# A change to a kernel

A Trainium2 kernel in raw Bass. Each change is traced through the code before it is run; then its result is given, and at the end why.

## The inputs

From the reference program:

~~~python
kernel_name = 'mk_prb_d1_jaxref_r4_476f96'
~~~

The reference program's inputs, by name, type and shape:

~~~text
L0_attn_u: float32 [1, 2048, 512]
L0_attn_in_proj_w: float32 [2320, 512]
L0_attn_conv_w: float32 [1280, 4]
L0_attn_conv_b: float32 [1280]
L0_attn_dt_bias: float32 [16]
L0_attn_A_log: float32 [16]
L0_attn_D_skip: float32 [16]
L0_attn_norm_w: float32 [1024]
L0_attn_out_proj_w: float32 [512, 1024]
L0_ffn_w_gate_router: float32 [8, 512]
L0_ffn_w_gate_proj: float32 [8, 192, 512]
L0_ffn_w_up_proj: float32 [8, 192, 512]
L0_ffn_w_down_proj: float32 [8, 512, 192]
~~~

## The kernel

This version passes the check below. Parts that the changes do not touch are left out, as marked.

~~~python
from contextlib import ExitStack
import concourse.bass as bass
from concourse import mybir
ALU = mybir.AluOpType
ACT = mybir.ActivationFunctionType
AX = mybir.AxisListType
F32 = mybir.dt.float32
F32R = mybir.dt.float32r
BF16 = mybir.dt.bfloat16
U32 = mybir.dt.uint32
I32 = mybir.dt.int32
P = 128
TOKENS, D = 2048, 512
KD = D // P
INNER, STATE, HEADS, HD, TAPS = 1024, 128, 16, 64, 4
XB = INNER // P
CB = XB + 2
E, F = 8, 192
FH = F // 2
T = TOKENS // P
G = T // 2
GT = 2 * P
C = HEADS + E
J = 2 * T + E
# ... lines 25 to 31 left out
class Area:
    def __init__(self, nc, start, end):
        self.nc, self.at, self.end = nc, start, end
    def __call__(self, name, shape, dt=F32):
        size = SIZES[dt]
        for n in shape[1:]:
            size *= n
        at, self.at = self.at, self.at + (size + 31) // 32 * 32
        assert self.at <= self.end, (name, self.at, self.end)
        return self.nc.alloc_sbuf_tensor_at(name, shape, dt, offset=at)
def block(nc, x, w_in, w_dtr, w_out, conv_w, conv_b, dt_bias, a_log, d_skip, norm_w,
          w_gu, w_down, ident_in, tri_in, stri_in, row_in, part_in, out):
    ctx = ExitStack()
    with ctx:
        def sem(name):
            return ctx.enter_context(nc.semaphore(name))
# ... lines 48 to 50 left out
        xth_d = dram("xth_d", (G, P, KD, GT))
        xtl_d = dram("xtl_d", (G, P, KD, GT))
        cs_d = dram("cs_d", (T, HEADS, P))
        y_d = dram("y_d", (J * P, D))
        start = (nc.sbuf_base + 63) // 32 * 32
        top = nc.sbuf_usable_end // 32 * 32
        weights_size = E * (KD * 2 * F + 2 * D) * 2 * 4
        lasting = Area(nc, start, top)
        ident = lasting("ident", [P, P])
        tri = lasting("tri", [P, P])
        cs_tok = lasting("cs_tok", [P, T, HEADS])
        dt_tok = lasting("dt_tok", [P, T, HEADS])
        slot_u = lasting("slot_u", [P, 2, T], U32)
        prob = lasting("prob", [P, 2, T])
# ... lines 65 to 74 left out
        win_stage = Area(nc, lasting.at, top)("win_stage", [P, KD - 1, (CB + XB) * P])
        slice_size = (CB + XB) * P * 4
        stage_in = sem("stage_in")
        front_done = sem("front_done")
        with nc.Block() as engines:
            front_parts = front(nc, Area(nc, lasting.at, top - weights_size), sem, x, w_dtr, dt_bias, a_log,
                                w_gu, w_down, ident_in, tri_in, stri_in, row_in, part_in, xn_d, xth_d, xtl_d, cs_d,
                                ident, tri, cs_tok, dt_tok, slot_u, prob, idx, eidx, guh, gul, dh, dl, odd_stage, front_done)
            expert_parts = experts(nc, Area(nc, lasting.at + PRE * slice_size, top - weights_size), sem, w_in, win_stage, stage_in,
                                   xn_d, y_d, ident, idx, eidx, guh, gul, dh, dl, front_done)
            for name in ("sync", "gpsimd", "scalar", "vector", "tensor"):
                def both(eng, name=name):
                    front_parts[name](eng)
# ... lines 88 to 94 stand in the diff
def by_twos(eng, n, body):
    body(0, 0, 0)
    with eng.Fori(0, (n - 2) // 2) as i:
        body(i * 2 + 1, 1, i)
        body(i * 2 + 2, 0, i + 1)
    body(n - 1, 1, (n - 1) // 2)
def static(i, *values):
    return isinstance(i, int) and i in values
def front(nc, area, sem, x, w_dtr_in, dt_bias, a_log, w_gu, w_down, ident_in, tri_in, stri_in, row_in, part_in,
# ... lines 104 to 106 left out
        sb = area
# ... lines 108 to 110 left out
        part = sb("part", [P, 1])
# ... lines 112 to 125 left out
        over = Area(nc, area.at, area.end)
# ... lines 127 to 136 left out
        sums = [over(f"sums{i}", [P, T, E], BF16) for i in range(2)]
# ... lines 138 to 165 left out
        w_in = [sem(f"ew_in{i}") for i in range(2)]
        w_hi = sem("ew_hi")
        w_lo = sem("ew_lo")
# ... lines 169 to 215 left out
            def body(q, par, r):
                if not static(q, NQ - 1):
                    if not static(q, 0):
                        sp.wait_ge(xn_out, q * 16)
                    sp.dma_start(xin[1 - par][:, :, :], xr[q + 1]).then_inc(x_in[1 - par], 16)
                sp.wait_ge(xn_done, q + 1)
                sp.dma_start(xnr[q], xin[par][:, :, :]).then_inc(xn_out, 16)
                sp.wait_ge(lo_done, q * 2 + 2 + 2)
                sp.dma_start(xth_d[q], xth[par][:, :, :].bitcast(F32)).then_inc(xt_out[par], 16)
                sp.dma_start(xtl_d[q], xtl[par][:, :, :].bitcast(F32)).then_inc(xt_out[par], 16)
# ... lines 226 to 239 left out
            def body(q, par, r):
                pool.wait_ge(mv_done, q + 1)
                pool.tensor_tensor(rstd[:, :], veps[:, :], nhalf[:, :], ALU.pow).then_inc(rstd_done, 1)
                if not static(q, 0, NQ - 1):
                    pool.wait_ge(w_lo, q * 2)
                    pool.dma_start(gur[1 - par][:, :, :], w_gu[q + 1]).then_inc(w_in[1 - par], 16)
                    pool.dma_start(dr[1 - par][:, :, :], w_down[q + 1]).then_inc(w_in[1 - par], 16)
# ... lines 247 to 456 left out
            def body(q, par, r):
                pe.wait_ge(xn_done, q + 1)
                for j in range(2):
                    pe.wait_ge(lo_done, q * 2 + j + 1)
                    for k in range(KD):
                        tr = pe.transpose(pt[j][:, k, :], xin[par][:, j, k * P:(k + 1) * P], ident[:, :])
                    tr.then_inc(tr_done, 1)
                if not static(q, 0):
                    project(q - 1, 1 - par)
# ... lines 466 to 492 left out
def experts(nc, area, sem, w_in, win_stage, stage_in, xn_d, y_d, ident, idx, eidx, guh, gul, dh, dl, front_done):
    with ExitStack() as ctx:
        sb = area
# ... lines 496 to 513 left out
        xg_in = [sem(f"xg_in{i}") for i in range(2)]
        xtr = sem("xtr")
# ... lines 516 to 532 left out
            def body(j, par, r):
                sp.wait_ge(y_done, j + 1 + CR)
                sp.dma_start(y_t[j], yo[par][:, :]).then_inc(y_out[par], 16)
# ... lines 536 to 542 left out
            def body(j, par, r):
                pool.wait_ge(xtr, j + CR - 1) if not static(j, 0) else None
                pool.tensor_copy(ic[par][:, :], idx[:, bass.ds(j, 1)]).then_inc(ic_done, 1)
                pool.wait_ge(ic_done, j + 1)
                pool.sem_inc(ic_ready, 1)
                pool.indirect_dma_start(xg[par][:, :], None, xn_d,
                                        bass.IndirectOffsetOnAxis(ap=ic[par][:, 0:1], axis=0)).then_inc(xg_in[par], 16)
# ... lines 550 to 572 left out
        def vector(dve):
# ... lines 574 to 585 left out
            def body(j, par, r):
# ... lines 587 to 590 left out
                dve.wait_ge(htr, j) if not static(j, 0) else None
# ... lines 592 to 595 left out
                dve.tensor_tensor(hl[par][:, :, :], ph[par][:, :, :], hh[par][:, :, :].bitcast(F32),
                                  ALU.subtract).then_inc(h_lo, 1)
            low(0, 0)
            by_twos(dve, J, body)
        def tensor(pe):
            pe.sem_inc(xtr, CR)
            pe.sem_inc(down, CR)
            pe.wait_ge(front_done, 1)
            def turn(j, par, r):
                pe.wait_ge(xg_in[par], r * 16 + 16)
                pe.wait_ge(x_lo, j - 1 + CR) if not static(j, 0) else None
                for k in range(KD):
                    tr = pe.transpose(px[par][:, k, :], xg[par][:, k * P:(k + 1) * P], ident[:, :])
                tr.then_inc(xtr, 1)
            def of(ww, e, k):
                return ww[:, bass.ds(e, 1), k, :].rearrange("p e n -> p (e n)")
            def gate_up(j, par, e):
# ... lines 613 to 619 left out
                mm.then_inc(gu, 1)
            def down_product(j, par, e):
                pe.wait_ge(h_lo, j + 3)
                pe.wait_ge(y_done, j - 1 + CR) if not static(j, 0) else None
# ... lines 624 to 628 left out
                mm.then_inc(down, 1)
            def turn_hidden(j, par):
                pe.wait_ge(h_done, j + 3)
                pe.wait_ge(h_lo, j + 1)
                for k in range(2):
                    tr = pe.transpose(ph[par][:, k, :], h[:, k * FH:(k + 1) * FH], ident[:, :])
                tr.then_inc(htr, 1)
            def expert_of(j):
                return pe.value_load(eidx[0:1, bass.ds(j, 1)], min_val=0, max_val=E - 1)
            def body(j, par, r):
                gate_up(j, par, expert_of(j))
                if not static(j, J - 1):
                    turn(j + 1, 1 - par, r + par)
                if not static(j, 0):
                    down_product(j - 1, 1 - par, expert_of(j - 1))
                turn_hidden(j, par)
            turn(0, 0, 0)
# ... lines 646 to 663 stand in the diff
        conv_w = sb("conv_w", [P, CB, TAPS])
        conv_b = sb("conv_b", [P, CB])
        d_skip = sb("d_skip", [P, XB])
# ... lines 667 to 692 stand in the diff
        ya = [sb(f"ya{i}", [P, D]) for i in range(2)]
# ... lines 694 to 701 stand in the diff
        pk = pb("pk", [P, 4, P])
        po = pb("po", [P, D])
        w_in_s = [sem(f"w_in_s{k}") for k in range(PRE, KD)]
        w_hi = sem("w_hi")
        w_lo = sem("w_lo")
# ... lines 707 to 713 stand in the diff
        ya_in = [sem(f"ya_in{i}") for i in range(2)]
        sidx_done = sem("sidx_done")
        sidx_ready = sem("sidx_ready")
        pw_done = sem("pw_done")
        ra_done = sem("ra_done")
        in_full = sem("in_full")
        inx_free = sem("inx_free")
        tz_done = sem("tz_done")
        inz_free = sem("inz_free")
        halo = sem("halo")
        tap = sem("tap")
        ctap = sem("ctap")
        txd = sem("txd")
        xs_done = sem("xs_done")
        btr = sem("btr")
        btok_done = sem("btok_done")
        xtr = sem("xtr_m")
        xdt_done = sem("xdt_done")
        cst_done = sem("cst_done")
        dsub = sem("dsub")
        dec_done = sem("dec_done")
        seg = sem("seg")
        me = sem("me")
        e2_done = sem("e2_done")
        cbt = sem("cbt")
        cbm_done = sem("cbm_done")
        m_done = sem("m_done")
        xdd_done = sem("xdd_done")
        st = sem("st")
        yoff = sem("yoff")
        ydiag = sem("ydiag")
        ye = sem("ye")
        yd = sem("yd")
        cdec = sem("cdec")
        cadd = sem("cadd")
        yadd = sem("yadd")
        ygate = sem("ygate")
        ysqd = sem("ysqd")
# ... lines 752 to 754 left out
        var_done = sem("var_done")
        rstd_done = sem("rstd_done_m")
# ... lines 757 to 788 stand in the diff
                                 cs_d[t][half * XB:(half + 1) * XB, :].unsqueeze(0).broadcast_to([HD, XB, P])
                                 ).then_inc(e2_in, 16)
# ... lines 791 to 818 stand in the diff
        def _(pool):
            for s in (yadd, ygate, xdd_done, cdec, rstd_done):
                pool.sem_inc(s, CR)
# ... lines 822 to 849 stand in the diff
                                     ).then_inc(sidx_done, 1)
                    pool.wait_ge(sidx_done, t + 1)
                    pool.sem_inc(sidx_ready, 1)
# ... lines 853 to 862 stand in the diff
                    pool.tensor_tensor(y[:, :, :], y[:, :, :], e2[:, :, :], ALU.add).then_inc(yadd, 1)
                    pool.wait_ge(yadd, t + 1 + CR)
                    pool.wait_ge(inz_free, g * NZ + NZ + CR)
# ... lines 866 to 940 stand in the diff
            for s in (inx_free, btok_done, dec_done, me, e2_done, ysqd):
                act.sem_inc(s, CR)
# ... lines 943 to 980 stand in the diff
        def _(dve):
            for s in (inz_free, xs_done, xdt_done, cbm_done, m_done, ye, yd, cadd, var_done, o_done, ctap, res_done):
                dve.sem_inc(s, CR)
            dve.sem_inc(o_out, 16)
            dve.memset(ones[:, :], 1.0).then_inc(prep, 1)
            dve.memset(carry[:, :, :, :], 0.0).then_inc(prep, 1)
# ... lines 987 to 1016 stand in the diff
                        dve.tensor_tensor(
                            xdt[:, 4 * half:4 * half + 4, :, :],
                            pxb[half][:, :, :].rearrange("p b (a d) -> p b a d", a=2),
                            dt_tok[:, bass.ds(t, 1), :].rearrange("p t (a b) -> p (t b) a", a=2)
                            [:, 4 * half:4 * half + 4, :].unsqueeze(3).broadcast_to([P, 4, 2, HD]),
# ... lines 1022 to 1072 stand in the diff
                dve.wait_ge(o_out, t * 16 + 16)
# ... lines 1074 to 1088 stand in the diff
                for b in range(XB):
# ... lines 1090 to 1122 stand in the diff
                            cols = carry[:, 4 * half + b, :, :].rearrange("p a d -> p (a d)")
                            mm = pe.matmul(py[0][:, b, :], cols, xs[par][:, XB + 1, tok], start=True, stop=True)
                        mm.then_inc(yoff, 1)
                    def diag(half):
                        pe.wait_ge(yd, t * 2 + half + CR)
# ... lines 1128 to 1151 stand in the diff
    import concourse.bacc as bacc
    from concourse.bass_utils import run_bass_kernel_spmd as run
    a = {k: np.ascontiguousarray(v) for k, v in inputs.items()}
    w = a["L0_attn_in_proj_w"]
    zw, xw, dtw = w[:INNER], w[INNER:INNER + CB * P], w[INNER + CB * P:]
# ... lines 1157 to 1194 left out
~~~

## The check

Each version is built for the chip and then run in the instruction-level simulator with its race detector on. The run must end, and the outputs must be finite and agree with the reference within bounds. A version can fail by a data race, a semaphore race, a deadlock, NaN or inf, wrong values, a read of memory that it has not written, or a refusal by the build. The simulator fills memory that was never written with NaN and refuses most reads of bytes that still belong to an earlier tile.

## Change 1, to the kernel above

~~~diff
--- before.py
+++ after.py
@@ -88,7 +88,7 @@
                     expert_parts[name](eng)
                 {"sync": engines.sync, "gpsimd": engines.gpsimd, "scalar": engines.scalar,
                  "vector": engines.vector, "tensor": engines.tensor}[name](both)
-        mamba(nc, Area(nc, lasting.at + (KD - 1) * slice_size, top), win_stage, stage_in, sem, x, w_in, w_out, conv_w, conv_b, d_skip,
+        mamba(nc, Area(nc, lasting.at + (KD - 1) * slice_size, top), lasting.at, win_stage, stage_in, sem, x, w_in, w_out, conv_w, conv_b, d_skip,
               norm_w, xth_d, xtl_d, cs_d, y_d, ident, tri, cs_tok, dt_tok, slot_u, prob, out)
 PRE = 2
 CR = 1
@@ -646,18 +646,26 @@
             by_twos(pe, J, body)
             down_product(J - 1, 1, expert_of(J - 1))
         return {"sync": sync, "gpsimd": gpsimd, "scalar": scalar, "vector": vector, "tensor": tensor}
-def mamba(nc, area, win_stage, stage_in, sem, x, w_in, w_out_in, conv_w_in, conv_b_in, d_skip_in, norm_w_in,
+def mamba(nc, area, stage_at, win_stage, stage_in, sem, x, w_in, w_out_in, conv_w_in, conv_b_in, d_skip_in, norm_w_in,
           xth_d, xtl_d, cs_d, y_d, ident, tri, cs_tok, dt_tok, slot_u, prob, out):
     NX, NZ = CB // 2, XB // 2
-    NP = NX + NZ
-    PAIRS = ((0, 1, 2, 3, 4), (5, 6, 7, 8))
+    PAIRS = ((True, 0), (True, 1), (True, 2), (False, 0), (True, 3), (True, 4), (False, 1), (False, 2), (False, 3))
+    NP = len(PAIRS)
+    assert NP == NX + NZ
+    TAKEN = ((0, 1, 2, 3), (4, 5, 6, 7, 8))
     with ExitStack() as ctx:
         sb = area
         def pb(name, shape):
             return ctx.enter_context(nc.psum_tensor(name, shape, F32))
-        flat = win_stage[:, :, :].rearrange("p k n -> p (k n)")
-        sizes = (HEADS * P, INNER, INNER, INNER, INNER)
-        starts = [sum(sizes[:n]) for n in range(len(sizes))]
+        wlast = sb("wlast", [P, (CB + XB) * P])
+        wraw = [win_stage[:, k, :] for k in range(KD - 1)] + [wlast[:, :]]
+        over = Area(nc, stage_at, sb.at)
+        m = [over(f"m{i}", [P, HEADS, P]) for i in range(2)]
+        xdt = over("xdt", [P, XB, 2, HD])
+        xdd = over("xdd", [P, XB, 2, HD])
+        y = over("y", [P, XB, P])
+        ysq = over("ysq", [P, XB, P])
+        xl1 = over("xl1", [P, KD, GT], F32R)
         wh = sb("wh", [P, KD, (CB + XB) * P], F32R)
         wl = sb("wl", [P, KD, (CB + XB) * P], F32R)
         wo = sb("wo", [P, XB, D])
@@ -667,26 +675,20 @@
         norm_w = sb("norm_w", [P, XB])
         ones = sb("ones", [P, 1])
         nhalf = sb("nhalf1", [P, 1])
-        xh = sb("xh", [P, KD, GT], F32R)
-        xl = sb("xl", [P, KD, GT], F32R)
+        xh = [sb(f"xh{i}", [P, KD, GT], F32R) for i in range(2)]
+        xl = [sb("xl0", [P, KD, GT], F32R), xl1]
         HALO = TAPS - 1
         raw = sb("raw", [P, CB, HALO + GT])
         xs = [sb(f"xs{i}", [P, CB, GT]) for i in range(2)]
         zs = [sb(f"zs{i}", [P, XB, GT]) for i in range(2)]
         tx = [sb(f"tx{i}", [P, 2, GT]) for i in range(2)]
-        tz = [sb(f"tz{i}", [P, 2, GT]) for i in range(2)]
-        m = flat[:, starts[0]:starts[0] + HEADS * P].rearrange("p (h l) -> p h l", h=HEADS)
         e2 = sb("e2", [P, XB, P])
-        cst = sb("cst", [P, HEADS])
-        dec = sb("dec", [P, HEADS])
-        cd = sb("cd", [P, HEADS])
-        xdt = flat[:, starts[1]:starts[1] + INNER].rearrange("p (b a d) -> p b a d", b=XB, a=2)
-        xdd = flat[:, starts[2]:starts[2] + INNER].rearrange("p (b a d) -> p b a d", b=XB, a=2)
+        cst = [sb(f"cst{i}", [P, HEADS]) for i in range(2)]
+        dec = [sb(f"dec{i}", [P, HEADS]) for i in range(2)]
+        cd = [sb(f"cd{i}", [P, HEADS]) for i in range(2)]
         btok = sb("btok", [P, P])
         cbm = sb("cbm", [P, P])
         carry = sb("carry", [P, XB, 2, HD])
-        y = flat[:, starts[3]:starts[3] + INNER].rearrange("p (b l) -> p b l", b=XB)
-        ysq = flat[:, starts[4]:starts[4] + INNER].rearrange("p (b l) -> p b l", b=XB)
         var = sb("var", [P, 1])
         rstd = sb("rstdy", [P, 1])
         res = sb("res", [P, D])
@@ -694,8 +696,6 @@
         pwt = sb("pwt", [P, 2])
         sidx = sb("sidx", [P, 2], U32)
         o = sb("o", [P, D])
-        wlast = sb("wlast", [P, (CB + XB) * P])
-        wraw = [win_stage[:, k, :] for k in range(KD - 1)] + [wlast[:, :]]
         pi = [pb(f"pi{i}", [P, 2, GT]) for i in range(2)]
         pxb = [pb(f"pxb{i}", [P, 4, P]) for i in range(2)]
         py = [pb(f"py{i}", [P, 4, P]) for i in range(2)]
@@ -707,7 +707,7 @@
         c_in = sem("c_in")
         prep = sem("prep")
         nh_done = sem("nh_done_m")
-        xg_in = sem("xg_in")
+        xg_in = [sem(f"xt_in{i}") for i in range(2)]
         bc_in = sem("bc_in")
         e2_in = sem("e2_in")
         res_in = sem("res_in")
@@ -757,32 +757,24 @@
         res_done = sem("res_done")
         o_done = sem("o_done")
         o_out = sem("o_out")
-        CR = 1
         block = ctx.enter_context(nc.Block())
         out_t = out.rearrange("(t p) d -> t p d", p=P)
         x_t = x.rearrange("(t p) d -> t p d", p=P)
         def groups(eng, body):
-            body(0, 0)
-            with eng.Fori(0, (G - 2) // 2) as i:
-                body(i * 2 + 1, 1)
-                body(i * 2 + 2, 0)
-            body(G - 1, 1)
-        def is_last(g):
-            return isinstance(g, int) and g == G - 1
+            by_twos(eng, G, lambda g, par, r: body(g, par))
         @block.sync
         def _(sp):
             for k in range(PRE, KD):
                 sp.dma_start(wraw[k], w_in[:, k, :]).then_inc(w_in_s[k - PRE], 16)
-            sp.dma_start(wo[:, :, :], w_out_in).then_inc(c_in, 16)
             sp.dma_start(conv_w[:, :, :], conv_w_in).then_inc(c_in, 16)
             sp.dma_start(conv_b[:, :], conv_b_in).then_inc(c_in, 16)
             sp.dma_start(d_skip[:, :], d_skip_in).then_inc(c_in, 16)
             sp.dma_start(norm_w[:, :], norm_w_in).then_inc(c_in, 16)
-            def load_x(g):
-                sp.dma_start(xh[:, :, :].bitcast(F32), xth_d[g]).then_inc(xg_in, 16)
-                sp.dma_start(xl[:, :, :].bitcast(F32), xtl_d[g]).then_inc(xg_in, 16)
-            def load_decays(t):
-                sp.dma_start(m[:, :, :], cs_d[t].unsqueeze(0).broadcast_to([P, HEADS, P])).then_inc(bc_in, 16)
+            def load_x(g, par):
+                sp.dma_start(xh[par][:, :, :].bitcast(F32), xth_d[g]).then_inc(xg_in[par], 16)
+                sp.dma_start(xl[par][:, :, :].bitcast(F32), xtl_d[g]).then_inc(xg_in[par], 16)
+            def load_decays(t, c):
+                sp.dma_start(m[c][:, :, :], cs_d[t].unsqueeze(0).broadcast_to([P, HEADS, P])).then_inc(bc_in, 16)
             def load_decays2(t):
                 for half in range(2):
                     sp.dma_start(e2[half * HD:(half + 1) * HD, :, :],
@@ -791,28 +783,32 @@
             def store(t):
                 sp.wait_ge(o_done, t + 1 + CR)
                 sp.dma_start(out_t[t], o[:, :]).then_inc(o_out, 16)
-            load_x(0)
-            load_decays2(0)
-            sp.wait_ge(w_lo, KD - 1)
-            load_decays(0)
-            sp.wait_ge(in_full, NP + CR)
-            load_x(1)
+            load_x(0, 0)
+            sp.dma_start(wo[:, :, :], w_out_in).then_inc(c_in, 16)
+            sp.wait_ge(w_lo, KD)
+            load_decays(0, 0)
+            load_x(1, 1)
             def body(g, par):
                 for c in range(2):
                     t = g * 2 + c
-                    if c == 0 and not (isinstance(g, int) and g in (0, G - 1)):
+                    if not static(t, T - 1):
+                        sp.wait_ge(ydiag, t * 2 + CR)
+                        load_decays(t + 1, 1 - c)
+                    if c == 0 and not static(g, G - 2, G - 1):
                         sp.wait_ge(in_full, g * NP + NP + CR)
-                        load_x(g + 1)
-                    if not (isinstance(t, int) and t == 0):
+                        load_x(g + 2, par)
+                    sp.wait_ge(yadd, t + CR)
+                    load_decays2(t)
+                    if not static(t, 0):
                         store(t - 1)
                     sp.dma_start(res[:, :], x_t[t]).then_inc(res_in, 16)
-                    if is_last(g) and c == 1:
-                        continue
-                    sp.wait_ge(ydiag, t * 2 + 2 + CR)
-                    load_decays(t + 1)
-                    sp.wait_ge(yadd, t + 1 + CR)
-                    load_decays2(t + 1)
-            groups(sp, body)
+            body(0, 0)
+            body(1, 1)
+            with sp.Fori(0, (G - 4) // 2) as i:
+                body(i * 2 + 2, 0)
+                body(i * 2 + 3, 1)
+            body(G - 2, 0)
+            body(G - 1, 1)
             store(T - 1)
             sp.wait_ge(o_out, 16 * T + 16)
         @block.gpsimd
@@ -822,28 +818,29 @@
             pool.sem_inc(tree, 3)
             pool.memset(nhalf[:, :], -0.5).then_inc(nh_done, 1)
             pool.wait_ge(nh_done, 1)
-            def out_parts(t):
+            def sums(t):
                 pool.wait_ge(ysqd, t + 1 + CR)
                 pool.tensor_tensor(ysq[:, 0:4, :], ysq[:, 0:4, :], ysq[:, 4:8, :], ALU.add).then_inc(tree, 1)
                 pool.wait_ge(tree, t * 3 + 4)
                 pool.tensor_tensor(ysq[:, 0:2, :], ysq[:, 0:2, :], ysq[:, 2:4, :], ALU.add).then_inc(tree, 1)
                 pool.wait_ge(tree, t * 3 + 5)
                 pool.tensor_tensor(ysq[:, 0:1, :], ysq[:, 0:1, :], ysq[:, 1:2, :], ALU.add).then_inc(tree, 1)
+            def factor(t):
                 pool.wait_ge(var_done, t + 1 + CR)
                 pool.wait_ge(o_done, t + CR)
                 pool.tensor_tensor(rstd[:, :], var[:, :], nhalf[:, :], ALU.pow).then_inc(rstd_done, 1)
             def body(g, par):
                 for c in range(2):
                     t = g * 2 + c
-                    first = isinstance(t, int) and t == 0
+                    first = static(t, 0)
                     pool.wait_ge(xdt_done, t * 2 + 2 + CR)
                     pool.wait_ge(dec_done, t + 1 + CR)
                     pool.wait_ge(st, t + CR)
                     pool.tensor_tensor(xdd[:, :, :, :], xdt[:, :, :, :],
-                                       dec[:, :].rearrange("p (a b) -> p b a", a=2).unsqueeze(3)
+                                       dec[c][:, :].rearrange("p (a b) -> p b a", a=2).unsqueeze(3)
                                        .broadcast_to([P, XB, 2, HD]), ALU.mult).then_inc(xdd_done, 1)
                     if not first:
-                        out_parts(t - 1)
+                        sums(t - 1)
                     if not first:
                         pool.wait_ge(res_done, t + CR)
                     pool.tensor_copy(sidx[:, :], slot_u[:, :, bass.ds(t, 1)].rearrange("p k t -> p (k t)")
@@ -853,10 +850,12 @@
                     for n in range(2):
                         pool.indirect_dma_start(ya[n][:, :], None, y_d, bass.IndirectOffsetOnAxis(ap=sidx[:, n:n + 1], axis=0)
                                                 ).then_inc(ya_in[n], 16)
+                    if not first:
+                        factor(t - 1)
                     pool.wait_ge(yoff, t * 2 + 2 + CR)
                     pool.wait_ge(cadd, t * 2 + CR)
                     pool.tensor_tensor(carry[:, :, :, :], carry[:, :, :, :],
-                                       cd[:, :].rearrange("p (a b) -> p b a", a=2).unsqueeze(3)
+                                       cd[c][:, :].rearrange("p (a b) -> p b a", a=2).unsqueeze(3)
                                        .broadcast_to([P, XB, 2, HD]), ALU.mult).then_inc(cdec, 1)
                     pool.wait_ge(yd, t * 2 + 2 + CR)
                     pool.wait_ge(ye, t * 2 + 2 + CR)
@@ -866,75 +865,69 @@
                     pool.tensor_tensor(y[:, :, :], y[:, :, :], zs[par][:, :, c * P:(c + 1) * P],
                                        ALU.mult).then_inc(ygate, 1)
             groups(pool, body)
-            out_parts(T - 1)
-        def stage_x_act(act, g, i, par):
-            act.wait_ge(in_full, g * NP + i + 1 + CR)
-            if i == 0:
-                act.wait_ge(ctap, g * (3 * CB) + CR)
-                act.copy(raw[:, :, 0:HALO], raw[:, :, GT:GT + HALO]).then_inc(halo, 1)
-                act.wait_ge(halo, g + 1)
-            act.copy(raw[:, 2 * i:2 * i + 2, HALO:HALO + GT], pi[i % 2][:, :, :]).then_inc(inx_free, 1)
-            act.wait_ge(inx_free, g * NX + i + 1 + CR)
-            for b in (2 * i, 2 * i + 1):
-                act.activation(xs[par][:, b, :], raw[:, b, 0:GT], ACT.Identity, bias=conv_b[:, b:b + 1],
-                               scale=conv_w[:, b, 0:1]).then_inc(tap, 1)
-        def tanh_x_act(act, g, i, par):
-            act.wait_ge(ctap, g * (3 * CB) + 6 * i + 6 + CR)
-            act.wait_ge(xs_done, g * NX + i - 1 + CR) if i >= 2 or not (isinstance(g, int) and g == 0) else None
-            act.activation(tx[i % 2][:, :, :], xs[par][:, 2 * i:2 * i + 2, :], ACT.Tanh).then_inc(txd, 1)
-        def stage_z_act(act, g, i):
-            act.wait_ge(in_full, g * NP + i + 1 + CR)
-            j = i - NX
-            act.wait_ge(inz_free, g * NZ + j - 1 + CR) if j >= 2 or not (isinstance(g, int) and g == 0) else None
-            act.activation(tz[j % 2][:, :, :], pi[i % 2][:, :, :], ACT.Tanh, scale=0.5).then_inc(tz_done, 1)
-        def stage_act(act, g, i, par):
-            if i < NX:
-                stage_x_act(act, g, i, par)
+            sums(T - 1)
+            factor(T - 1)
+        def stage_act(act, g, n, par):
+            convolved, i = PAIRS[n]
+            act.wait_ge(in_full, g * NP + n + 1 + CR)
+            if convolved:
+                if i == 0:
+                    act.wait_ge(ctap, g * (3 * CB) + CR)
+                    act.copy(raw[:, :, 0:HALO], raw[:, :, GT:GT + HALO]).then_inc(halo, 1)
+                    act.wait_ge(halo, g + 1)
+                act.copy(raw[:, 2 * i:2 * i + 2, HALO:HALO + GT], pi[n % 2][:, :, :]).then_inc(inx_free, 1)
+                act.wait_ge(inx_free, g * NX + i + 1 + CR)
+                for b in (2 * i, 2 * i + 1):
+                    act.activation(xs[par][:, b, :], raw[:, b, 0:GT], ACT.Identity, bias=conv_b[:, b:b + 1],
+                                   scale=conv_w[:, b, 0:1]).then_inc(tap, 1)
             else:
-                stage_z_act(act, g, i)
-            if 1 <= i <= NX:
-                tanh_x_act(act, g, i - 1, par)
-        def stage_dve(dve, g, i, par):
-            if i < NX:
+                act.activation(zs[par][:, 2 * i:2 * i + 2, :], pi[n % 2][:, :, :], ACT.Tanh, scale=0.5
+                               ).then_inc(tz_done, 1)
+            convolved, i = PAIRS[n - 1]
+            if n and convolved:
+                act.wait_ge(ctap, g * (3 * CB) + 6 * i + 6 + CR)
+                if i >= 2 or not static(g, 0):
+                    act.wait_ge(xs_done, g * NX + i - 1 + CR)
+                act.activation(tx[i % 2][:, :, :], xs[par][:, 2 * i:2 * i + 2, :], ACT.Tanh).then_inc(txd, 1)
+        def stage_dve(dve, g, n, par):
+            convolved, i = PAIRS[n]
+            if convolved:
                 for k in range(1, TAPS):
                     for b in (2 * i, 2 * i + 1):
-                        n = 6 * i + 2 * (k - 1) + (b - 2 * i)
                         if k == 1:
                             dve.wait_ge(tap, g * CB + b + 1)
                         else:
-                            dve.wait_ge(ctap, g * (3 * CB) + n - 1 + CR)
+                            dve.wait_ge(ctap, g * (3 * CB) + 6 * i + 2 * (k - 1) + (b - 2 * i) - 1 + CR)
                         dve.scalar_tensor_tensor(out=xs[par][:, b, :], in0=raw[:, b, k:k + GT],
                                                  scalar=conv_w[:, b, k:k + 1], in1=xs[par][:, b, :],
                                                  op0=ALU.mult, op1=ALU.add).then_inc(ctap, 1)
             else:
-                j = i - NX
-                dve.wait_ge(tz_done, g * NZ + j + 1)
-                dve.scalar_tensor_tensor(out=zs[par][:, 2 * j:2 * j + 2, :], in0=tz[j % 2][:, :, :], scalar=1.0,
-                                         in1=pi[i % 2][:, :, :], op0=ALU.add, op1=ALU.mult).then_inc(inz_free, 1)
-            if 1 <= i <= NX:
-                j = i - 1
-                dve.wait_ge(txd, g * NX + j + 1)
-                dve.scalar_tensor_tensor(out=xs[par][:, 2 * j:2 * j + 2, :], in0=tx[j % 2][:, :, :], scalar=1.0,
-                                         in1=xs[par][:, 2 * j:2 * j + 2, :], op0=ALU.add,
+                dve.wait_ge(tz_done, g * NZ + i + 1)
+                zz = zs[par][:, 2 * i:2 * i + 2, :]
+                dve.scalar_tensor_tensor(out=zz, in0=zz, scalar=1.0, in1=pi[n % 2][:, :, :],
+                                         op0=ALU.add, op1=ALU.mult).then_inc(inz_free, 1)
+            convolved, i = PAIRS[n - 1]
+            if n and convolved:
+                dve.wait_ge(txd, g * NX + i + 1)
+                xx = xs[par][:, 2 * i:2 * i + 2, :]
+                dve.scalar_tensor_tensor(out=xx, in0=tx[i % 2][:, :, :], scalar=1.0, in1=xx, op0=ALU.add,
                                          op1=ALU.mult).then_inc(xs_done, 1)
-        def stage_pe(pe, g, i):
-            first = isinstance(g, int) and g == 0
-            if i == 0:
-                pe.wait_ge(xg_in, g * 32 + 32)
-            if i < 2:
-                if not first:
-                    pe.wait_ge(inz_free, g * NZ - (i == 1) + CR)
-            elif i - 2 < NX:
-                pe.wait_ge(inx_free, g * NX + i - 1 + CR)
-            else:
-                pe.wait_ge(inz_free, g * NZ + i - 2 - NX + 1 + CR)
+        def stage_pe(pe, g, n, par, r):
+            convolved, i = PAIRS[n]
+            if n == 0:
+                pe.wait_ge(xg_in[par], r * 32 + 32)
+            if n >= 2:
+                conv2, i2 = PAIRS[n - 2]
+                pe.wait_ge(inx_free, g * NX + i2 + 1 + CR) if conv2 else pe.wait_ge(inz_free, g * NZ + i2 + 1 + CR)
+            elif not static(g, 0):
+                pe.wait_ge(inz_free, g * NZ - n + CR)
             for h in range(2):
-                n = 0
-                cols = slice((2 * i + h) * P, (2 * i + h + 1) * P)
-                for ww, xx in ((wh, xh), (wl, xh), (wh, xl)):
+                at = (2 * i + h + (0 if convolved else CB)) * P
+                k3 = 0
+                for ww, xx in ((wh, xh[par]), (wl, xh[par]), (wh, xl[par])):
                     for k in range(KD):
-                        mm = pe.matmul(pi[i % 2][:, h, :], ww[:, k, cols], xx[:, k, :], start=n == 0, stop=n == 11)
-                        n += 1
+                        mm = pe.matmul(pi[n % 2][:, h, :], ww[:, k, at:at + P], xx[:, k, :], start=k3 == 0, stop=k3 == 11)
+                        k3 += 1
             mm.then_inc(in_full, 1)
         @block.scalar
         def _(act):
@@ -943,38 +936,55 @@
             for k in range(KD):
                 act.wait_ge(stage_in, 16 * PRE) if k < PRE else act.wait_ge(w_in_s[k - PRE], 16)
                 act.copy(wh[:, k, :], wraw[k]).then_inc(w_hi, 1)
-            act.wait_ge(prep, 5)
-            for i in range(NP):
-                stage_act(act, 0, i, 0)
+            act.wait_ge(prep, 4)
+            def decay_factors(t, c):
+                act.wait_ge(dsub, t + 1)
+                if not static(t, 0):
+                    act.wait_ge(cdec, t - 1 + CR)
+                act.activation(dec[c][:, :], dec[c][:, :], ACT.Exp)
+                act.activation(cd[c][:, :], m[c][:, :, P - 1], ACT.Exp).then_inc(dec_done, 1)
+                act.wait_ge(dec_done, t + 1 + CR)
+            def kernel_part(t, c, part, parts):
+                for h in range(HEADS * part // parts, HEADS * (part + 1) // parts):
+                    act.activation(m[c][:, h, :], m[c][:, h, :], ACT.Relu, bias=cst[c][:, h:h + 1],
+                                   scale=-1.0).then_inc(seg, 1)
+                if part == parts - 1:
+                    act.wait_ge(seg, t * HEADS + HEADS)
+                    act.activation(m[c][:, :, :], m[c][:, :, :], ACT.Exp, scale=-1.0).then_inc(me, 1)
             def square(t):
                 act.wait_ge(ygate, t + 1 + CR)
                 act.wait_ge(ss, t + CR)
                 act.activation(ysq[:, :, :], y[:, :, :], ACT.Square).then_inc(ysqd, 1)
+            for n in range(NP):
+                stage_act(act, 0, n, 0)
+                if n == 3:
+                    decay_factors(0, 0)
+                if n > 3:
+                    kernel_part(0, 0, n - 4, NP - 4)
             def body(g, par):
                 for c in range(2):
                     t = g * 2 + c
-                    first = isinstance(t, int) and t == 0
+                    taken = TAKEN[c] if not static(g, G - 1) else ()
+                    more = not static(t, T - 1)
                     act.wait_ge(btr, t + 1)
                     act.wait_ge(st, t + CR)
                     act.copy(btok[:, :], pk[:, 0, :]).then_inc(btok_done, 1)
-                    act.wait_ge(dsub, t + 1)
-                    act.wait_ge(xdd_done, t + CR)
-                    act.activation(dec[:, :], dec[:, :], ACT.Exp)
-                    act.wait_ge(cdec, t + CR)
-                    act.activation(cd[:, :], m[:, :, P - 1], ACT.Exp).then_inc(dec_done, 1)
+                    for n in taken[:1]:
+                        stage_act(act, g + 1, n, 1 - par)
                     act.wait_ge(e2_in, t * 32 + 32)
                     act.activation(e2[:, :, :], e2[:, :, :], ACT.Exp).then_inc(e2_done, 1)
-                    if not first:
+                    if more:
+                        decay_factors(t + 1, 1 - c)
+                        kernel_part(t + 1, 1 - c, 0, 4)
+                    if not static(t, 0):
                         square(t - 1)
-                    act.wait_ge(dec_done, t + 1 + CR)
-                    for h in range(HEADS):
-                        act.activation(m[:, h, :], m[:, h, :], ACT.Relu, bias=cst[:, h:h + 1],
-                                       scale=-1.0).then_inc(seg, 1)
-                    act.wait_ge(seg, t * HEADS + HEADS)
-                    act.activation(m[:, :, :], m[:, :, :], ACT.Exp, scale=-1.0).then_inc(me, 1)
-                    if not is_last(g):
-                        for i in PAIRS[c]:
-                            stage_act(act, g + 1, i, 1 - par)
+                    for part in range(1, 4):
+                        for n in taken[part:part + 1]:
+                            stage_act(act, g + 1, n, 1 - par)
+                        if more:
+                            kernel_part(t + 1, 1 - c, part, 4)
+                    for n in taken[4:]:
+                        stage_act(act, g + 1, n, 1 - par)
             groups(act, body)
             square(T - 1)
         @block.vector
@@ -987,30 +997,47 @@
             for k in range(KD):
                 dve.wait_ge(w_hi, k + 1)
                 dve.tensor_tensor(wl[:, k, :], wraw[k], wh[:, k, :].bitcast(F32), ALU.subtract).then_inc(w_lo, 1)
-            dve.memset(raw[:, :, :], 0.0).then_inc(prep, 1)
+            dve.memset(raw[:, :, GT:GT + HALO], 0.0).then_inc(prep, 1)
             dve.wait_ge(c_in, 80)
-            dve.tensor_scalar(conv_w[:, :, :], conv_w[:, :, :], 0.5, None, ALU.mult).then_inc(prep, 1)
+            dve.tensor_scalar(conv_w[:, :, :], conv_w[:, :, :], 0.5, None, ALU.mult)
             dve.tensor_scalar(conv_b[:, :], conv_b[:, :], 0.5, None, ALU.mult).then_inc(prep, 1)
+            def decay_differences(t, c):
+                dve.wait_ge(bc_in, t * 16 + 16)
+                if not static(t, 0):
+                    dve.wait_ge(me, t - 1 + CR)
+                    dve.wait_ge(xdd_done, t - 1 + CR)
+                dve.tensor_copy(cst[c][:, :], cs_tok[:, bass.ds(t, 1), :].rearrange("p t h -> p (t h)")
+                                ).then_inc(cst_done, 1)
+                dve.wait_ge(cst_done, t + 1)
+                dve.tensor_tensor(dec[c][:, :], m[c][:, :, P - 1], cst[c][:, :], ALU.subtract).then_inc(dsub, 1)
+            for n in range(NP):
+                stage_dve(dve, 0, n, 0)
+                if n == 1:
+                    decay_differences(0, 0)
             for b in range(XB):
                 ins = dve.tensor_scalar(wo[:, b, :], wo[:, b, :], norm_w[:, b:b + 1], 0.5, ALU.mult, ALU.mult)
             ins.then_inc(prep, 1)
-            for i in range(NP):
-                stage_dve(dve, 0, i, 0)
             def body(g, par):
                 for c in range(2):
                     t = g * 2 + c
                     tok = slice(c * P, (c + 1) * P)
-                    first = isinstance(t, int) and t == 0
-                    dve.wait_ge(bc_in, t * 16 + 16)
-                    dve.wait_ge(me, t + CR)
-                    dve.wait_ge(res_done, t + CR)
-                    dve.tensor_copy(pwt[:, :], prob[:, :, bass.ds(t, 1)].rearrange("p k t -> p (k t)")
-                                    ).then_inc(pw_done, 1)
-                    dve.tensor_copy(cst[:, :], cs_tok[:, bass.ds(t, 1), :].rearrange("p t h -> p (t h)")
-                                    ).then_inc(cst_done, 1)
-                    dve.wait_ge(cst_done, t + 1)
-                    dve.wait_ge(xdd_done, t + CR)
-                    dve.tensor_tensor(dec[:, :], m[:, :, P - 1], cst[:, :], ALU.subtract).then_inc(dsub, 1)
+                    first = static(t, 0)
+                    taken = TAKEN[c] if not static(g, G - 1) else ()
+                    def decayed(half):
+                        blocks = slice(4 * half, 4 * half + 4)
+                        dve.wait_ge(yoff, t * 2 + half + 1 + CR)
+                        dve.wait_ge(e2_done, t + 1 + CR)
+                        dve.tensor_tensor(e2[:, blocks, :], py[0][:, :, :], e2[:, blocks, :], ALU.mult).then_inc(ye, 1)
+                    def own(half):
+                        dve.wait_ge(ydiag, t * 2 + half + 1 + CR)
+                        if half == 0:
+                            dve.wait_ge(op, t + CR)
+                            dve.wait_ge(ysqd, t + CR)
+                        for b in range(4 * half, 4 * half + 4):
+                            ins = dve.scalar_tensor_tensor(
+                                out=y[:, b, :], in0=xs[par][:, b, tok], scalar=d_skip[:, b:b + 1],
+                                in1=py[1][:, b - 4 * half, :], op0=ALU.mult, op1=ALU.add)
+                        ins.then_inc(yd, 1)
                     dve.wait_ge(ydiag, t * 2 + CR)
                     for half in range(2):
                         dve.wait_ge(xtr, t * 2 + half + 1)
@@ -1022,51 +1049,50 @@
                             ALU.mult).then_inc(xdt_done, 1)
                     dve.wait_ge(cbt, t + 1)
                     dve.tensor_tensor(cbm[:, :], pk[:, 1, :], tri[:, :], ALU.mult).then_inc(cbm_done, 1)
-                    pairs = PAIRS[c] if not is_last(g) else ()
-                    for i in pairs[:2]:
-                        stage_dve(dve, g + 1, i, 1 - par)
                     dve.wait_ge(me, t + 1 + CR)
                     dve.wait_ge(cbm_done, t + 1 + CR)
-                    dve.tensor_tensor(m[:, :, :], m[:, :, :],
+                    dve.tensor_tensor(m[c][:, :, :], m[c][:, :, :],
                                       cbm[:, :].unsqueeze(1).broadcast_to([P, HEADS, P]), ALU.mult).then_inc(m_done, 1)
+                    if not static(t, T - 1):
+                        decay_differences(t + 1, 1 - c)
+                    for n in taken[:2]:
+                        stage_dve(dve, g + 1, n, 1 - par)
+                    if not first:
+                        variance(t - 1)
+                    decayed(0)
                     if not first:
                         finish(t - 1)
-                    dve.wait_ge(e2_done, t + 1 + CR)
-                    dve.wait_ge(pw_done, t + 1)
-                    dve.wait_ge(res_in, t * 16 + 16)
-                    dve.wait_ge(ya_in[0], t * 16 + 16)
-                    dve.scalar_tensor_tensor(out=res[:, :], in0=ya[0][:, :], scalar=pwt[:, 0:1], in1=res[:, :],
-                                             op0=ALU.mult, op1=ALU.add).then_inc(ra_done, 1)
-                    for half in range(2):
-                        blocks = slice(4 * half, 4 * half + 4)
-                        dve.wait_ge(yoff, t * 2 + half + 1 + CR)
-                        dve.tensor_tensor(e2[:, blocks, :], py[0][:, :, :], e2[:, blocks, :], ALU.mult).then_inc(ye, 1)
-                        dve.wait_ge(ydiag, t * 2 + half + 1 + CR)
-                        dve.wait_ge(op, t + CR)
-                        dve.wait_ge(ysqd, t + CR)
-                        for b in range(4 * half, 4 * half + 4):
-                            ins = dve.scalar_tensor_tensor(
-                                out=y[:, b, :], in0=xs[par][:, b, tok], scalar=d_skip[:, b:b + 1],
-                                in1=py[1][:, b - 4 * half, :], op0=ALU.mult, op1=ALU.add)
-                        ins.then_inc(yd, 1)
-                        if half == 0:
-                            for i in pairs[2:3]:
-                                stage_dve(dve, g + 1, i, 1 - par)
-                    dve.wait_ge(ra_done, t + 1)
-                    dve.wait_ge(ya_in[1], t * 16 + 16)
-                    dve.scalar_tensor_tensor(out=res[:, :], in0=ya[1][:, :], scalar=pwt[:, 1:2], in1=res[:, :],
-                                             op0=ALU.mult, op1=ALU.add).then_inc(res_done, 1)
+                    decayed(1)
+                    own(0)
+                    for n in taken[2:3]:
+                        stage_dve(dve, g + 1, n, 1 - par)
+                    own(1)
                     dve.wait_ge(cdec, t + 1 + CR)
                     for half in range(2):
                         dve.wait_ge(st, t + 1 + CR)
                         sl = carry[:, 4 * half:4 * half + 4, :, :].rearrange("p b a d -> p (b a d)")
                         dve.tensor_tensor(sl, pxb[half][:, :, :].rearrange("p b l -> p (b l)"), sl,
                                           ALU.add).then_inc(cadd, 1)
-                    for i in pairs[3:]:
-                        stage_dve(dve, g + 1, i, 1 - par)
-            def finish(t):
+                    for n in taken[3:4]:
+                        stage_dve(dve, g + 1, n, 1 - par)
+                    dve.wait_ge(res_done, t + CR)
+                    dve.tensor_copy(pwt[:, :], prob[:, :, bass.ds(t, 1)].rearrange("p k t -> p (k t)")
+                                    ).then_inc(pw_done, 1)
+                    dve.wait_ge(pw_done, t + 1)
+                    dve.wait_ge(res_in, t * 16 + 16)
+                    dve.wait_ge(ya_in[0], t * 16 + 16)
+                    dve.scalar_tensor_tensor(out=res[:, :], in0=ya[0][:, :], scalar=pwt[:, 0:1], in1=res[:, :],
+                                             op0=ALU.mult, op1=ALU.add).then_inc(ra_done, 1)
+                    dve.wait_ge(ra_done, t + 1)
+                    dve.wait_ge(ya_in[1], t * 16 + 16)
+                    dve.scalar_tensor_tensor(out=res[:, :], in0=ya[1][:, :], scalar=pwt[:, 1:2], in1=res[:, :],
+                                             op0=ALU.mult, op1=ALU.add).then_inc(res_done, 1)
+                    for n in taken[4:]:
+                        stage_dve(dve, g + 1, n, 1 - par)
+            def variance(t):
                 dve.wait_ge(ss, t + 1 + CR)
                 dve.tensor_scalar(var[:, :], pk[:, 2, 0:1], 0.25 / INNER, EPS, ALU.mult, ALU.add).then_inc(var_done, 1)
+            def finish(t):
                 dve.wait_ge(rstd_done, t + 1 + CR)
                 dve.wait_ge(op, t + 1 + CR)
                 dve.wait_ge(res_done, t + 1 + CR)
@@ -1074,15 +1100,16 @@
                 dve.scalar_tensor_tensor(out=o[:, :], in0=po[:, :], scalar=rstd[:, 0:1], in1=res[:, :],
                                          op0=ALU.mult, op1=ALU.add).then_inc(o_done, 1)
             groups(dve, body)
+            variance(T - 1)
             finish(T - 1)
         @block.tensor
         def _(pe):
             for s in (in_full, st, yoff, ydiag, op, ss):
                 pe.sem_inc(s, CR)
             pe.wait_ge(w_lo, KD)
-            for i in range(NP):
-                stage_pe(pe, 0, i)
-            pe.wait_ge(prep, 6)
+            for n in range(NP):
+                stage_pe(pe, 0, n, 0, 0)
+            pe.wait_ge(prep, 5)
             def project(t):
                 pe.wait_ge(ygate, t + 1 + CR)
                 pe.wait_ge(o_done, t + CR)
@@ -1090,33 +1117,17 @@
                     mm = pe.matmul(po[:, :], y[:, b, :], wo[:, b, :], start=b == 0, stop=b == XB - 1)
                 mm.then_inc(op, 1)
                 pe.wait_ge(tree, t * 3 + 6)
-                pe.wait_ge(cbm_done, t + 2 + CR) if not (isinstance(t, int) and t == T - 1) else None
+                if not static(t, T - 1):
+                    pe.wait_ge(cbm_done, t + 2 + CR)
                 pe.matmul(pk[:, 2, 0:1], ysq[:, 0, :], ones[:, :], start=True, stop=True).then_inc(ss, 1)
-            def body(g, par):
+            def body(g, par, r):
                 for c in range(2):
                     t = g * 2 + c
                     tok = slice(c * P, (c + 1) * P)
-                    first = isinstance(t, int) and t == 0
-                    pairs = PAIRS[c] if not is_last(g) else ()
-                    pe.wait_ge(xs_done, g * NX + NX + CR)
-                    pe.wait_ge(var_done, t - 1 + CR) if not first and not (isinstance(t, int) and t == 1) else None
-                    pe.transpose(pk[:, 0, :], xs[par][:, XB, tok], ident[:, :]).then_inc(btr, 1)
-                    pe.wait_ge(cadd, t * 2 + CR)
-                    for half in range(2):
-                        for b in range(4):
-                            tr = pe.transpose(pxb[half][:, b, :], xs[par][:, 4 * half + b, tok], ident[:, :])
-                        tr.then_inc(xtr, 1)
-                    for i in pairs[:1]:
-                        stage_pe(pe, g + 1, i)
-                    pe.wait_ge(btok_done, t + 1 + CR)
-                    pe.matmul(pk[:, 1, :], xs[par][:, XB, tok], xs[par][:, XB + 1, tok], start=True,
-                              stop=True).then_inc(cbt, 1)
-                    for i in pairs[1:2]:
-                        stage_pe(pe, g + 1, i)
-                    if not first:
-                        project(t - 1)
-                    for i in pairs[2:3]:
-                        stage_pe(pe, g + 1, i)
+                    taken = TAKEN[c] if not static(g, G - 1) else ()
+                    def stage(n):
+                        for k in taken[n:n + 1]:
+                            stage_pe(pe, g + 1, k, 1 - par, r + par)
                     def off(half):
                         pe.wait_ge(ye, t * 2 + half + CR)
                         for b in range(4):
@@ -1128,24 +1139,40 @@
                         for b in range(4):
                             for a in range(2):
                                 mm = pe.matmul(py[1][a * HD:(a + 1) * HD, b, :], xdt[:, 4 * half + b, a, :],
-                                               m[:, a * XB + 4 * half + b, :], start=True, stop=True)
+                                               m[c][:, a * XB + 4 * half + b, :], start=True, stop=True)
                         mm.then_inc(ydiag, 1)
+                    pe.wait_ge(xs_done, g * NX + NX + CR)
+                    if not static(t, 0, 1):
+                        pe.wait_ge(var_done, t - 1 + CR)
+                    pe.wait_ge(btok_done, t + CR)
+                    pe.matmul(pk[:, 1, :], xs[par][:, XB, tok], xs[par][:, XB + 1, tok], start=True,
+                              stop=True).then_inc(cbt, 1)
+                    pe.transpose(pk[:, 0, :], xs[par][:, XB, tok], ident[:, :]).then_inc(btr, 1)
+                    pe.wait_ge(cadd, t * 2 + CR)
+                    for half in range(2):
+                        for b in range(4):
+                            tr = pe.transpose(pxb[half][:, b, :], xs[par][:, 4 * half + b, tok], ident[:, :])
+                        tr.then_inc(xtr, 1)
+                    stage(0)
+                    stage(1)
+                    if not static(t, 0):
+                        project(t - 1)
                     off(0)
+                    stage(2)
+                    off(1)
+                    pe.wait_ge(m_done, t + 1 + CR)
+                    diag(0)
+                    pe.wait_ge(btok_done, t + 1 + CR)
                     pe.wait_ge(xdd_done, t + 1 + CR)
                     for half in range(2):
                         mm = pe.matmul(pxb[half][:, :, :].rearrange("p b l -> p (b l)"), btok[:, :],
                                        xdd[:, 4 * half:4 * half + 4, :, :].rearrange("p b a d -> p (b a d)"),
                                        start=True, stop=True)
                     mm.then_inc(st, 1)
-                    pe.wait_ge(m_done, t + 1 + CR)
-                    diag(0)
-                    for i in pairs[3:4]:
-                        stage_pe(pe, g + 1, i)
-                    off(1)
                     diag(1)
-                    for i in pairs[4:]:
-                        stage_pe(pe, g + 1, i)
-            groups(pe, body)
+                    stage(3)
+                    stage(4)
+            by_twos(pe, G, body)
             project(T - 1)
 def kernel(**inputs):
     import numpy as np
~~~

### Trace

1. The diff, hunk by hunk.
 - The `mamba` call gains `lasting.at`. `PAIRS` becomes nine (convolved, i) entries, and `TAKEN` splits them 4 and 5.
 - A new `over` area from `stage_at` holds `m[2]`, `xdt`, `xdd`, `y`, `ysq` and `xl1`. `wlast` moves to the front of `sb`.
 - `xh`, `xl`, `cst`, `dec` and `cd` become pairs, and `tz` goes.
 - `xg_in` becomes two semaphores, while `bc_in` stays one.
 - sync: `load_decays(t + 1, 1 - c)` moves ahead of chunk t's work, and `load_x` runs two groups ahead.
 - gpsimd: `out_parts` is split into `sums` and `factor`.
 - scalar and vector: stages follow `PAIRS`, decay work runs one chunk early, and `prep` drops from 6 to 5.
 - tensor: `cbt` goes before `btr`, and diag and state are reordered. `groups` uses `by_twos`.

2. Space. A slice is 18*128*4 = 9216 B, so `over` spans 4*9216 = 36864 B. Its contents are 2*8192 + 5*4096 = 36864 B, an exact fit. `sb` gains one `xh` (4096) and three 64 B tiles, and loses `tz` (4096), so it grows by 192 B. The named `sb` tiles total 181216 B, plus 27648 B of stage, plus the lasting area, whose lines 65 to 74 are left out. The sum cannot be completed; about 212.5 KB against about 212,800 B fits if only `idx` and `eidx` are hidden there.

3. Can `over` be written while `wraw` is still read? ACT copies slice k, then DVE subtracts after `w_hi` k+1 and raises `w_lo`. SP runs `sp.wait_ge(w_lo, KD)` before `load_decays(0, 0)` and `load_x(1, 1)`. `xdt`, `y`, `xdd` and `ysq` are written later in that chain. Closed.

4. `prep`: ones 1, carry 2, raw 3, conv_b 4, wo 5. ACT waits 4 and PE waits 5. The `conv_w` scaling has no increment, but it precedes `conv_b` on DVE, a strict FIFO. DVE's own reads of `conv_w` follow `tap`, which ACT raises after `prep` 4. The raw memset covers only columns 256 to 258. The halo copy fills 0 to 2 from them and each pair's copy fills 3 to 258, so nothing unwritten is read.

5. PE stages on `pi[n % 2]`. n=2 waits on X0, and n=5 waits on Z0 through `inz_free`. For g>0, n=0 waits g*4+1, which is Z3 (n=8, same bank), and n=1 waits g*4, which is Z2 (n=7). `xg_in[par]` waits r*32+32 with r = g//2: group 1 uses r=0, group 2 gets r+par = 1, group 7 uses 3. Reload of `xh[par]` waits `in_full` g*9+10, after which all of group g's products are done. Counts agree.

6. `zs[1-par]` is now written by ACT's Tanh. Its old reader is the pool gating of chunk 2g-1. Z0 is n=3, taken in part 3, after `square(t - 1)` waits `ygate` t+CR. Closed. The early tap write to `xs[1-par]` follows `in_full` of stage 0, which PE issues after `cadd` 2t+1, itself behind `own(1)` on DVE. Closed too.

7. Paired decay tiles. `cst[c]` reuse waits `me` t-1+CR, `dec[c]` waits `xdd_done` t-1+CR, and `cd[c]` waits `cdec` t-1+CR: each covers chunk t-2. Reloading `m[1-c]` waits `ydiag` 2t+CR, the last product of t-1. Buffer reuse is ordered.

8. Can two `bc_in` DMAs be in flight together? Every chunk's load raises the same `bc_in` by 16, and DVE waits `bc_in, t * 16 + 16`. For t=1: SP waits `ydiag` 3. That needs `diag(1)` of chunk 0, which waits `yd` 2, which is `own(0)` on DVE, behind `decay_differences(1, 1)`, which has waited `bc_in` 32. So load 2 starts only after loads 0 and 1 have landed. The same chain holds at t=7 and at t=14, where load 15 is issued.

9. For t=0 the chain is absent. SP issues `load_decays(0, 0)`, then `load_x(1, 1)`, enters `body(0, 0)` and waits `ydiag, t * 2 + CR` = 1. PE gives that 1 at its start with `pe.sem_inc(s, CR)`, so `load_decays(1, 1)` goes out at once. SP has no wait on `bc_in` and none on anything DVE does after load 0. The removed code waited `ydiag, t * 2 + 2 + CR` = 3 before load 1, which did imply consumption of load 0.

10. Consequence: DVE's first `decay_differences(0, 0)` waits `bc_in` 16 while two DMAs, each worth 16, may both be adding. The Trainium skill's DMA page says that a DMA's engines finish independently, that completion is not FIFO per issuing engine, and that two DMAs in flight sharing one semaphore can let the wait pass before the first has fully landed. Being on one SP queue gives the increments of these two loads no order. `xg_in` was split by parity in this same diff, for two loads in flight; `bc_in` was not. Nothing closes this.

11. The `pk` bank. `cbt` now precedes `btr`. Does DVE's `cbm` read meet the `btr` write? DVE has waited `xtr` 2t+2 first, and PE issues those transposes after `btr`. Closed for PE. ACT's copy of `pk[:, 0, :]` and DVE's read of `pk[:, 1, :]` are no longer ordered: DVE waits for no `btok_done`. The Trainium skill's PSUM page counts reads by two engines in one bank and quadrant as a collision. Whether the detector reports two reads is not shown, so this is a second, weaker concern. The `ss` write is held by `tree`, hence by ACT's `square(t-1)`, which follows the copy.

12. Deadlock. PE stages 0 and 1 precede `project(t - 1)`. ACT runs `square(t - 1)` before stage 1, and DVE takes its first two stages before `variance`. Pool `sums`, then DVE `variance`, then pool `factor`, then DVE `finish` form a line without a return. `decay_factors(t + 1)` needs only `dsub`, raised after chunk t's `m_done`. No cycle appears.

13. Weighing: values, sizes and reuse hold. The fault met first lies in the prologue: `bc_in` at 16 can be met by increments of loads 0 and 1. It is there on every run, since `ydiag` 1 comes free. The unordered reads of bank `pk` come later and are less sure. The forecast is a semaphore race.

Verdict before the run: it fails with a semaphore race (chance of passing: 17 in 100).

### Result

The version failed with a semaphore race.

~~~text
SemaphoreRace: DVE (I-3002) waits for semaphore $170 bc_in >= 16, which can be met by SP (I-1706) (incremented it to 16) and also by SP (I-1710) (incremented it to 32): on hardware the wait may pass after either.
~~~

## Trying a fix

Steps 8 to 10 found it: DVE (I-3002) is the `bc_in` 16 wait of `decay_differences(0, 0)`; SP (I-1706) and SP (I-1710) fit loads 0 and 1, raising $170 to 16 and 32. A repair must hold load 1 until load 0 has landed.

~~~diff
--- before.py
+++ after.py
@@ -794,4 +794,5 @@
                     if not static(t, T - 1):
                         sp.wait_ge(ydiag, t * 2 + CR)
+                        sp.wait_ge(bc_in, t * 16 + 16)
                         load_decays(t + 1, 1 - c)
                     if c == 0 and not static(g, G - 2, G - 1):
~~~

Load t+1 now follows all `bc_in` increments that chunk t's wait counts, so it cannot stand in for any of them. The new SP wait needs only load t, already issued, so it closes no cycle; no space or semaphore is added, and the early load stays. The main risk is a fault hidden behind this one, chiefly step 11's unordered ACT and DVE reads of bank `pk`, or left-out space. Chance of passing: 80 in 100.

The patched version failed with a data race.

~~~text
PsumBankConflict: PSUM bank conflict (core 0): DVE READ(pk) and the earlier Activation READ(pk) both use PSUM bank 6, partitions 0-31, and nothing orders them: the earlier instruction is Activation instruction #249 and engine DVE is only synchronized with Activation instructions through #243. Two engines may not access one 2048-byte PSUM bank within the same 32-partition quadrant at the same time, reads included and whether or not their bytes overlap (here partitions 0-127 on Activation and 0-127 on DVE): the bank is one single-ported RAM per partition and the hardware does not arbitrate. On trn2 the NEFF runs to completion and NRT reports TRAINIUM_NC_ERROR_TYPE_PSUM_COLLISION (NRT_EXEC_COMPLETED_WITH_ERR, code 1004), a colliding read can return corrupted data and a colliding Activation or DVE write is mostly dropped; measured for every pairing of a PE write, an Activation read or write and a DVE read or write in one block, clean across quadrants and across banks. Order the two with a semaphore wait, or put them on different banks. (neuron-cc's scheduler fences such pairs, in a pass 
~~~

### A second try, on top of the first

The `bc_in` race is gone; a fault it hid, step 11's second concern, now shows. The message, cut at its end, names Activation instruction #249, likely `act.copy(btok[:, :], pk[:, 0, :])`, and a DVE read, likely `pk[:, 1, :]` for `cbm`. Both are in bank 6; DVE is synchronized with Activation only through #243. Before the change, PE waited `btok_done` t+1+CR before `cbt`, so `cbt` ordered the copy ahead of DVE. Now `cbt` precedes `btr` and waits only `btok_done` t+CR, the copy of chunk t-1. DVE needs the wait for chunk t itself. On PE before `cbt` it would undo the new order, so it goes on DVE before the read. That also orders `variance(t - 1)`; the next copy already follows `var_done` and `m_done` through PE.

~~~diff
--- before.py
+++ after.py
@@ -1050,4 +1050,5 @@
                             ALU.mult).then_inc(xdt_done, 1)
                     dve.wait_ge(cbt, t + 1)
+                    dve.wait_ge(btok_done, t + 1 + CR)
                     dve.tensor_tensor(cbm[:, :], pk[:, 1, :], tri[:, :], ALU.mult).then_inc(cbm_done, 1)
                     dve.wait_ge(me, t + 1 + CR)
~~~

The count t+1+CR includes ACT's initial CR and chunk t's copy, so both engines' reads of `pk` are now ordered. The copy needs `btr`, which PE issues right after `cbt`, and `st` of chunk t-1; ACT's earlier work needs nothing that DVE does later, so no cycle appears. What remains is the chance of a third fault hidden behind this one, in another bank or in the values. Chance of passing: 84 in 100.

The patched version passed the check.

The run confirms that with both waits in place the two reports are gone and no third fault shows; it was not on a chip. Both waits cure. The `bc_in` wait gives up only the overlap of loads 0 and 1, as `ydiag` implies it later. "A repair must hold load 1 until load 0 has landed" is false: splitting `bc_in` by `c`, as `xg_in` is, would let both fly. "On PE before `cbt` it would undo the new order" is not exact either: added there alone, the wait would deadlock, since the copy needs `btr`, which PE issues after `cbt`; only with `btr` moved ahead of `cbt` would it restore the old order.

## Why change 1 failed

Two rules decide the case. The first: DMAs in flight together need a semaphore each unless the wait asks for their full sum, as completion, by the Trainium skill's DMA page, is not FIFO per issuing engine.

The second message gives the second: two engines may not access one bank in the same quadrant at the same time, reads included.

A chip could be harmed by either. `bc_in` can reach 16 before `m[0]` has landed, so `dec` could use stale bytes; reads of `pk` that collide raise an error and can return wrong data.

The trace in hindsight. The forecast was right, and by the real cause. Steps 9 and 10 decided it: the free `ydiag` 1, then one semaphore for two loads.

Step 11's weaker concern was real as well. The run after the first repair settled what the step left open: the detector does report two unordered reads of one bank. The semaphore race had hidden it.

Step 12 is false in "`decay_factors(t + 1)` needs only `dsub`": called for t+1 it also waits `cdec` at t+CR, the carry scaling of chunk t-1. No cycle follows from that, and the patched version ran to its end.

Step 2 rests partly on left-out lines; its sums, 36864 B, 181216 B and growth of 192 B, recount correctly, and the patched version, which adds no space, was built.

To carry over. When a buffer is doubled so that its next load is issued earlier, check, in the prologue as well as in the loop, whether two loads can now be in flight on one semaphore while a wait counts only the first, counting any initial credit that lets the issuing wait pass at once. When instructions are reordered, check also which accesses by two engines to one PSUM bank and quadrant, reads included, the old order kept apart.
